# A change to a kernel

A Trainium2 kernel in raw Bass. Each change is traced through the code before it is run; then its result is given, and at the end why.

## The inputs

From the reference program:

~~~python
kernel_name = 'mk_pixart_seq_d2_seqx_r4_8d52cf'
~~~

The reference program's inputs, by name, type and shape:

~~~text
x: float32 [2, 1024, 256]
ctx_1024: float32 [2, 154, 256]
cond_1024: float32 [2, 256]
L0_xcond_Wq: float32 [256, 256]
L0_xcond_bq: float32 [256]
L0_xcond_Wkv: float32 [256, 512]
L0_xcond_bkv: float32 [512]
L0_xcond_Wp: float32 [256, 256]
L0_xcond_bp: float32 [256]
L0_xcond_Wss_q: float32 [256, 512]
L0_xcond_bss_q: float32 [512]
L0_xcond_Wss_kv: float32 [256, 512]
L0_xcond_bss_kv: float32 [512]
L1_xcond_ln_gamma: float32 [256]
L1_xcond_ln_beta: float32 [256]
L1_xcond_Wq: float32 [256, 256]
L1_xcond_Wk: float32 [256, 256]
L1_xcond_Wv: float32 [256, 256]
L1_xcond_router_W: float32 [768, 3]
L1_xcond_router_b: float32 [3]
L1_xcond_e_w1: float32 [3, 768, 512]
L1_xcond_e_b1: float32 [3, 512]
L1_xcond_e_w2: float32 [3, 512, 256]
L1_xcond_e_b2: float32 [3, 256]
L1_xcond_gate_w1: float32 [768, 256]
L1_xcond_gate_b1: float32 [256]
L1_xcond_gate_w2: float32 [256, 256]
L1_xcond_gate_b2: float32 [256]
L1_xcond_out_w: float32 [256, 256]
L1_xcond_out_b: float32 [256]
~~~

## The kernel

This version passes the check below. Parts that the changes do not touch are left out, as marked.

~~~python
from contextlib import ExitStack
import numpy as np
import concourse.bass as bass
from concourse import mybir
F32 = mybir.dt.float32
F32R = mybir.dt.float32r
I32 = mybir.dt.int32
ALU = mybir.AluOpType
ACT = mybir.ActivationFunctionType
AXX = mybir.AxisListType.X
P = 128
B, LQ, D = 2, 1024, 256
LK = 154
NH, DH = 16, 16
KC = D // P
CT = 512
NC = B * LQ // CT
CPB = NC // B
TJ = CT // P
GH = 4
NG = NH // GH
NU = NG + 1
GR = NC * NG
KP = 160
KT = LK - P
E, RH = 3, 512
HB = E * RH // P
GB = D // P
M1 = HB + GB
W1N = M1 * P
SC1 = LK + E
EPS = 1e-5
TAIL3 = 96
SM = {}
# ... lines 35 to 40 left out
SMW = _at
SHAPES = {
# ... lines 43 to 50 left out
def build(nc, dram, out):
    ctx = ExitStack()
    with ctx:
        def sem(name):
            return ctx.enter_context(nc.semaphore(name))
        def sb(name, shape, dt=F32, where=ctx):
            return where.enter_context(nc.sbuf_tensor(name, list(shape), dt))
        pair = ctx.enter_context(nc.psum_tensor("pair", [P, 2, 512], F32))
        bank = [ctx.enter_context(nc.psum_tensor(f"bank{i}", [P, 512], F32)) for i in range(6)]
        B_S, B_P, B_ST, B_U, B_TOK = [pair[:, i, :] for i in range(2)], bank[0:2], bank[2:4], bank[4], bank[5]
        B_Y, B_G, B_SC, B_H, B_F = B_S, bank[0], bank[1], bank[2:4], bank[4:6]
        SS_BANK = [B_U, B_P[1]]
        K_BANK = [B_ST[0], B_ST[1], B_P[0], B_P[1]]
        V_BANK = [B_U, B_TOK, B_ST[0], B_ST[1]]
        M_BANK = [B_TOK] * 4 + [(B_H[0], B_H[1], B_G)[n % 3] for n in range(8)]
# ... lines 66 to 83 left out
        kq = sb("kq", (P, KC, B, SC1))
# ... lines 85 to 92 left out
        def sm(name, i=0, n=1):
            return small[:, SM[name][0] + i:SM[name][0] + i + n]
# ... lines 95 to 110 left out
        KAW, KBW = GH * LK + P, GH * P + P
# ... lines 112 to 154 left out
        pe_ = sb("pe_", (P, 2, LK), F32, l1)
        nxf = sb("nxf", (P, KC, CT), F32, l1)
# ... lines 157 to 160 left out
        nmx = sb("nmx", (P, 2), F32, l1)
        sme = sb("sme", (P, 2), F32, l1)
        rec = sb("rec", (P, 2), F32, l1)
        lg = sb("lg", (P, TJ, E), F32, l1)
# ... lines 165 to 178 left out
        PE_PIECES = [("w1a", i) for i in range(4)] + [("ew2T", i) for i in range(3)]
# ... lines 180 to 193 left out
        l_r, l_t, nf_r, nh_r, nl_r = sem("l_ready"), sem("l_taken"), sem("nxf_ready"), sem("nxh_ready"), sem("nxl_ready")
        sc_d, nm1_r, e1_d, pn_r, w_t = sem("sc_done"), sem("nmx_ready"), sem("e1_done"), sem("pn_ready"), sem("w_taken")
        wh_r, w_r, lg_r, le_r, pr_r = sem("wh_ready"), sem("w_ready"), sem("lg_ready"), sem("le_ready"), sem("pr_ready")
        h_mm, h_r, g_mm, gz_r, th_r = sem("h_mm"), sem("h_ready"), sem("g_mm"), sem("gz_ready"), sem("th_ready")
        w2_r, hh_r, hl_r = sem("w2_split"), sem("hidden_hi"), sem("hidden_lo")
        y_mm, y_r, f_r, o_r = sem("y_mm"), sem("y_used"), sem("delta_ready"), sem("out_ready")
        rg_r, rs_r = sem("rsqrt_guess"), sem("rsqrt_ready")
        dch, pch = sem("vector_chain"), sem("pool_chain")
        OPS = [("pk", 0), ("v", 0), ("pk", 1), ("v", 1), ("kq", 0), ("b2", 0), ("kq", 1), ("b2", 1)]
        W2P = [[("w2", i, hf) for hf in range(2)] for i in range(3)]
        PREP = OPS + [("anchor", 0), ("mr", 0), ("anchor", 1), ("mr", 1), ("anchor", 2), ("cr",), ("anchor", 3),
                      *W2P[0], *W2P[1], *W2P[2]]
        PI = {t: n for n, t in enumerate(PREP)}
        def tile_steps(n):
            return ("uz", n), ("zt", n), ("wp", n)
        def l0_steps():
            yield ("proj", 0)
            for q in range(TJ):
                yield ("rows", 0, q)
                yield ("val", q)
            yield ("shift", 0)
            yield ("proj", 1)
            yield ("place", 1)
            prep = 0
            for g in range(GR):
                c, gi = divmod(g, NG)
                n, m = g + 1, g + 2
                fill = [()] * 6
                first = list(front1(0))
                if c > 0 and gi < 2:
                    fill = [(s,) for t in (0, 1) for s in tile_steps(TJ * (c - 1) + 2 * gi + t)]
                if c + 1 < NC:
                    if gi == 0:
                        fill[5] += (("stats", c + 1, 0),)
                    elif gi == 1:
                        fill[0] += (("stats", c + 1, 1),)
                        fill[1] += (("rsqrt", c + 1),)
                        fill[5] += (("norm", c + 1, 0),)
                    elif gi == 2:
                        fill[0] += (("xt", c + 1, 0), ("norm", c + 1, 1))
                        fill[1] += (("xt", c + 1, 1), ("split", c + 1, 0))
                        fill[2] += (("split", c + 1, 1),)
                if g == GR - 2:
                    fill[3] += tuple(first[0])
                    fill[5] += tuple(first[1])
                elif g == GR - 1:
                    for i in range(4):
                        fill[i] += tuple(first[2 + i])
                    fill[5] += tuple(first[6])
                for i in () if c and gi < 2 else (2, 5) if gi == 2 else (1, 3, 5):
                    if i == (5 if gi == 2 else 3) and c >= CPB:
                        fill[i] += (("m", 2 * (c - CPB) + gi - 2),)
                    elif prep < len(PREP):
                        fill[i] += (("prep", prep),)
                        prep += 1
                more = n < GR
                order = [("keys", g, 0), more and ("rows", n, 0), ("keys", g, 1), fill[0], ("keys", g, 2),
                         more and ("rows", n, 1), ("keys", g, 3), fill[1], ("keys", g, 4), more and ("rows", n, 2), fill[2]]
                if gi != 2:
                    order += [m < GR and ("proj", m), more and ("rows", n, 3), fill[3], ("av", g), fill[4]]
                else:
                    order += [more and ("rows", n, 3), fill[3], ("av", g), fill[4], m < GR and ("proj", m)]
                order += [more and ("shift", n), fill[5]]
                for step in order:
                    if step and isinstance(step[0], str):
                        yield step
                    elif step:
                        yield from step
            assert prep == len(PREP)
        MP = [(b, i) for b in (0, None, 1) for i in range(4)]
        NM0 = 4
        def m_hi(n):
            return n + 1 + min(max(n - 3, 0), 4)
        def front1(c):
            n = TJ * c
            yield (("ln_stats", c),)
            if c:
                yield ()
            yield (("ln", c, 0),)
            yield (("nxt", c, 0), ("ln", c, 1))
            yield (("nxt", c, 1),)
            yield (("nxf", c),)
            if c:
                yield ()
            yield (("score", n),)
            for j in range(TJ + 1):
                group = ()
                if j > 0:
                    group += (("wtr", n + j - 1),)
                if j < TJ:
                    group += (("weights", n + j),)
                if j + 1 < TJ:
                    group += (("score", n + j + 1),)
                yield group
            yield (("router", c),)
        def between_steps():
            first = iter(list(front1(0))[7:])
            tail = [s for j in range(TJ) for s in tile_steps(TJ * (NC - 1) + j)]
            for n in range(len(tail)):
                yield tail[n]
                if n < len(MP) - NM0:
                    yield ("m", NM0 + n)
                yield from next(first, ())
        def l1_steps():
            def products(c, m):
                yield ("part", c, m)
                if m % 4 == 3:
                    yield ("sum", c, m // 4)
            for c in range(NC):
                take = front1(c + 1) if c + 1 < NC else iter(())
                for i, m in enumerate(HORD):
                    yield ("hidden", c, m)
                    if m < HB:
                        yield ("hsplit", c, m)
                    if i > GB + 1:
                        yield from products(c, HORD[i - 2])
                    elif i < 2 and c:
                        yield from products(c - 1, HB - 2 + i)
                    if c and 2 <= i < 2 + TJ:
                        yield ("final", TJ * (c - 1) + i - 2)
                    if c == 0 and i < E:
                        yield ("w2_split", i)
                    if 3 <= i < 3 + TJ:
                        yield ("gate", TJ * c + i - 3)
                    yield from next(take, ())
            yield from products(NC - 1, HB - 2)
            yield from products(NC - 1, HB - 1)
            for j in range(TJ):
                yield ("final", TJ * (NC - 1) + j)
        LAST = TJ * (NC - 1)
        def tok_bank(n, step):
            return B_TOK if n < LAST else (B_TOK, B_U)[(3 * (n - LAST) + step) % 2]
        def feat(c):
            return [B_F[0][:, :], B_F[1][:, :]] if c else B_S
        HORD = [HB, HB + 1] + list(range(HB))
        def y_tile(j):
            return B_Y[j // 2][:, D * (j % 2):D * (j % 2) + D]
        def walk(steps, parts):
            for s in steps:
                if s[0] in parts:
                    parts[s[0]](*s[1:])
        block = ctx.enter_context(nc.Block())
        @block.sync
        def _(sp):
            def load(dst, name):
                sp.dma_start(dst, dram[name]).then_inc(ld[name], 16)
            load(small[:], "small")
            for half in (1, 0):
                sp.dma_start(wss[:, :, 4 * half:4 * half + 4, :], dram["wss"][:, :, 4 * half:4 * half + 4, :]).then_inc(ld_ss[half], 16)
                if half:
                    load(wk[:], "wk")
            load(wv[:], "wv")
            load(bv[:], "bv")
            load(wp[:], "wp")
            for c in range(1, NC):
                sp.dma_start(x[:, TJ * c:TJ * c + TJ, :], dram["x"][:, TJ * c:TJ * c + TJ, :]).then_inc(ld_x[c], 16)
            for n, (name, i) in enumerate(PE_PIECES):
                if n == 1:
                    sp.wait_ge(prep_r, len(OPS))
                    load(w1e[:], "w1e")
                if n:
                    pname, pi = PE_PIECES[n - 1]
                    sp.wait_ge(prep_mm, 1 + PI[("anchor", pi) if pname == "w1a" else ("w2", pi, 1)])
                w = min(512, SHAPES[name][2] - 512 * i)
                sp.dma_start(stage[0][:, :, 0:w], dram[name][:, :, 512 * i:512 * i + w]).then_inc(ld_a[n], 16)
            sp.wait_ge(x1_r, TJ * NC)
            load(gw2[:], "gw2")
            load(gb2[:], "gb2")
            for c in range(NC - 1):
                sp.wait_ge(o_r, TJ * c + TJ)
                sp.dma_start(out[:, TJ * c:TJ * c + TJ, :], x[:, TJ * c:TJ * c + TJ, :]).then_inc(stored, 16)
            for n in range(TJ * (NC - 1), TJ * NC):
                sp.wait_ge(o_r, n + 1)
                sp.dma_start(out[:, n, :], x[:, n, :]).then_inc(stored, 16)
            sp.wait_ge(stored, 16 * (NC - 1 + TJ))
        @block.gpsimd
        def _(pool):
            count = [0]
            def link(ins):
                count[0] += 1
                ins.then_inc(pch, 1)
                pool.wait_ge(pch, count[0])
# ... lines 376 to 403 left out
            def xb(c, half):
                if (c, half) == (0, 0):
                    pool.wait_ge(ld["bp"], 16)
                for j in (2 * half, 2 * half + 1):
                    n = TJ * c + j
                    pool.wait_ge(ln_r, n + 1)
                    g_.tensor_tensor(x[:, n, :], x[:, n, :], bp[:], ALU.add).then_inc(xb_r, 1)
            def newton(n):
                y, v, t = rs[:, 0, 0:TJ], rs[:, 1, 0:TJ], rs[:, 2, 0:TJ]
                pool.wait_ge(rg_r, n)
                for i in range(3):
                    link(g_.tensor_tensor(t, y, y, ALU.mult))
                    link(g_.tensor_tensor(t, t, v, ALU.mult))
                    link(g_.tensor_scalar(t, t, 1.5, None, ALU.subtract))
                    ins = g_.tensor_tensor(y, t, y, ALU.mult)
                    if i < 2:
                        link(ins)
                ins.then_inc(rs_r, 1)
            def piece(i):
                o = slice(256 * i, 256 * i + 256)
                pool.wait_ge(ld_b[i], 16)
                g_.tensor_copy(w1h[:, :, o], stage[1][:]).then_inc(w1_r, 1)
                pool.wait_ge(w1_r, 2 * i + 1)
                g_.tensor_tensor(w1l[:, :, o], stage[1][:], w1h[:, :, o], ALU.subtract).then_inc(w1_r, 1)
                if i + 1 < NW1:
                    pool.wait_ge(w1_r, 2 * i + 2)
                    pool.dma_start(stage[1][:], dram["w1n"][:, :, 256 * (i + 1):256 * (i + 2)]).then_inc(ld_b[i + 1], 16)
            def av(g):
                if g < NW1:
                    piece(g)
# ... lines 434 to 438 left out
            for b in range(B):
                pool.dma_start(mt[64:96, b, :], mt[32 * b:32 * b + 32, b, :]).then_inc(mt_r, 16)
            def hsplit(c, m):
                q = HB * c + m
                pool.wait_ge(hh_r, q + 1)
                g_.tensor_tensor(hs[:, q % 3, 1, :], hid[:, q % 2, :], hs[:, q % 3, 0, :], ALU.subtract).then_inc(hl_r, 1)
            def final(n):
                pool.wait_ge(f_r, n + 1)
                g_.tensor_tensor(x[:, n, :], x[:, n, :], acc[:, n % TJ, :], ALU.add).then_inc(o_r, 1)
            walk(l1_steps(), {"hsplit": hsplit, "final": final, "ln_stats": lambda c: newton(NC + c)})
        @block.scalar
        def _(act):
            def load(dst, name):
                act.dma_start(dst, dram[name]).then_inc(ld[name], 16)
# ... lines 453 to 456 left out
            A = nc.scalar.activation
# ... lines 458 to 473 left out
            def xt(c, half):
                b = c // CPB
                act.wait_ge(ln_t, 2 * c + half + 1)
                if c:
                    act.wait_ge(xl_r, 2 * (c - 1) + half + 1)
                o = 2 * P * half
                for k in range(KC):
                    A(xf[:, k, o:o + 2 * P], B_TOK[:, 2 * P * k:2 * P * k + 2 * P], ACT.Identity, bias=ssc[:, 2 + k, b:b + 1],
                      scale=ssc[:, k, b:b + 1]).then_inc(xf_r, 1)
# ... lines 483 to 485 left out
            for gi in range(NG):
                act.wait_ge(k_mm, gi + 1)
                A(kh[:, gi], K_BANK[gi][:, 0:B * KP].rearrange("p (b n) -> p b n", b=B), ACT.Identity,
                  bias=sm("bk", gi)).then_inc(kh_r, 1)
            def proj(g):
                act.wait_ge(pj_d, g + 1)
                if g >= 2:
                    act.wait_ge(st_d, (GH + 1) * (g - 1))
                A(qh[:, g % 2, :], B_P[g % 2][:, :], ACT.Identity, bias=sm("bq", g % NG)).then_inc(qh_r, 1)
            def keys(g, k):
                n = (GH + 1) * g + k
                act.wait_ge(st_d, n + 1)
                if k == 0 and g:
                    act.wait_ge(av_d, g)
                if n == 0:
                    act.wait_ge(v_r, 2 * B)
                A(pt[:, k, :], B_ST[n % 2][:, :], ACT.Exp, scale=DH ** -0.5).then_inc(ex_d, 1)
            def av(g):
                c = g // NG
                act.wait_ge(av_d, g + 1)
                if g == 0:
                    act.wait_ge(ka_r, B)
                if g >= NU:
                    act.wait_ge(uz_d, TJ * ((g - NU) // NG + 1))
                A(u[:, g % NU, :], B_U[:, :], ACT.Copy).then_inc(u_r, 1)
            def ztr(n):
                act.wait_ge(zt_d, n + 1)
                if n >= 2:
                    act.wait_ge(wp_d, n - 1)
                A(zt[:, n % 2, :, :], tok_bank(n, 1)[:, 0:D].rearrange("p (k n) -> p k n", k=KC), ACT.Copy).then_inc(zt_r, 1)
            def mpiece(n):
                b, i = MP[n]
                w = min(512, W1N - 512 * i)
                act.wait_ge(m_mm, n + 1)
                src = M_BANK[n]
                o = slice(512 * i, 512 * i + w)
                if b is None:
                    A(mt[0:32, 0, o], src[0:32, 0:w], ACT.Copy).then_inc(m_h, 1)
                    A(mt[32:64, 1, o], src[32:64, 0:w], ACT.Copy).then_inc(m_h, 1)
                else:
                    A(mh[:, b, o], src[:, 0:w], ACT.Copy).then_inc(m_h, 1)
            def nxf_(c):
                act.wait_ge(l_t, TJ * (c + 1))
                if c:
                    act.wait_ge(sc_d, TJ * c)
                for k in range(KC):
                    if c:
                        act.wait_ge(nl_r, KC * (c - 1) + k + 1)
                    A(nxf[:, k, :], feat(c)[k], ACT.Identity, bias=sm("beta", k), scale=sm("gamma", k)).then_inc(nf_r, 1)
            def score(n):
                act.wait_ge(nm1_r, n + 1)
                if n >= 2:
                    act.wait_ge(lg_r, n - 1)
                A(pe_[:, n % 2, :], B_SC[:, 0:LK], ACT.Exp, bias=nmx[:, n % 2:n % 2 + 1],
                  accum_out=sme[:, n % 2:n % 2 + 1]).then_inc(e1_d, 1)
            def router(c):
                act.wait_ge(w_t, TJ * (c + 1))
                if c == 0:
                    act.wait_ge(av_d, GR)
                if c >= 2:
                    act.wait_ge(h_mm, M1 * (c - 1))
                A(wh[:, c % 2, :], feat(c)[0][:, :], ACT.Copy).then_inc(wh_r, 1)
                A(wt[:, c % 2, :], feat(c)[1][0:TAIL3, :], ACT.Copy).then_inc(wh_r, 1)
                act.wait_ge(le_r, 2 * c + 1)
                A(le[:], lg[:], ACT.Exp).then_inc(le_r, 1)
            def hidden(c, m):
                n = M1 * c + HORD.index(m)
                act.wait_ge(h_mm, n + 1)
# ... lines 554 to 556 left out
                    dst = hg[:, m - HB, :]
                else:
                    q = HB * c + m
                    if q >= 2:
                        act.wait_ge(hl_r, q - 1)
                    dst = hid[:, q % 2, :]
                A(dst, B_H[n % 2][:, :], ACT.Silu, bias=ab1[:, m, c // CPB:c // CPB + 1]).then_inc(h_r, 1)
            def gate(n):
                act.wait_ge(gz_r, n + 1)
                if n >= TJ:
                    act.wait_ge(o_r, n - TJ + 1)
                A(th[:, n % TJ, :], gz[:, n % 2, :], ACT.Tanh, scale=0.5).then_inc(th_r, 1)
            first = {"m": mpiece, "nxf": nxf_, "score": score, "router": router}
            walk(l0_steps(), {"xt": xt, "proj": proj, "keys": keys, "av": av, "zt": ztr, **first})
            walk(between_steps(), {"zt": ztr, **first})
            walk(l1_steps(), {"nxf": nxf_, "score": score, "router": router, "hidden": hidden, "gate": gate})
        @block.vector
        def _(dve):
            V = nc.vector
            count = [0]
            def link(ins):
                count[0] += 1
                ins.then_inc(dch, 1)
                dve.wait_ge(dch, count[0])
            def stats(tiles):
                for t, src in tiles:
                    w = src.shape[0]
                    ins = V.bn_stats(st6[0:w, t, :], src)
                link(ins)
                for t, src in tiles:
                    w = src.shape[0]
                    ins = V.bn_aggr(mv[0:w, t, :], st6[0:w, t, :])
                link(ins)
            def guess(n=TJ):
                y, v, t = rs[:, 0, 0:n], rs[:, 1, 0:n], rs[:, 2, 0:n]
                link(V.tensor_scalar(v, mv[:, 0:n, 1], EPS, None, ALU.add))
                link(V.tensor_scalar(t.bitcast(I32), v.bitcast(I32), 1, None, ALU.logical_shift_right))
                V.tensor_scalar(y.bitcast(I32), t.bitcast(I32), -1.0, float(0x5F3759DF - 2 ** 31), ALU.mult, ALU.add)
                return V.tensor_scalar(v, v, 0.5, None, ALU.mult)
            def rsqrt(n=TJ):
                y, v, t = rs[:, 0, 0:n], rs[:, 1, 0:n], rs[:, 2, 0:n]
                link(guess(n))
                for _ in range(3):
                    link(V.tensor_tensor(t, y, y, ALU.mult))
                    link(V.tensor_tensor(t, t, v, ALU.mult))
                    link(V.scalar_tensor_tensor(y, t, 1.5, y, ALU.subtract, ALU.mult))
            def normalised(dst, t, src, rows=P):
                return V.tensor_scalar(dst, src, mv[0:rows, t, 0:1], rs[0:rows, 0, t:t + 1], ALU.subtract, ALU.mult)
            def norm(c, half):
                if c and half == 0:
                    dve.wait_ge(rs_r, c)
                for j in (2 * half, 2 * half + 1):
                    n = TJ * c + j
                    if n >= 2:
                        dve.wait_ge(ln_t, 2 * c + half)
                    normalised(lnt[:, j % 2, :], j, x[:, n, :]).then_inc(ln_r, 1)
            def xsplit(c, half):
                o = slice(2 * P * half, 2 * P * half + 2 * P)
                dve.wait_ge(xf_r, KC * (2 * c + half + 1))
                if c:
                    dve.wait_ge(pj_d, NG * c)
                V.tensor_copy(xh[:, :, o], xf[:, :, o]).then_inc(xh_r, 1)
                dve.wait_ge(xh_r, 2 * c + half + 1)
                V.tensor_tensor(xl[:, :, o], xf[:, :, o], xh[:, :, o], ALU.subtract).then_inc(xl_r, 1)
# ... lines 621 to 655 left out
            def place(b):
                for j in range(GH):
                    r = slice(32 * j, 32 * j + 32)
                    for dst, o, w in ((LK * j, 0, LK), (LK * GH + 32 * j, P, KT)):
                        ins = V.tensor_copy(ka[r, b, :, dst:dst + w], kg[r, :, b, o:o + w])
                ins.then_inc(ka_r, 1)
# ... lines 662 to 681 left out
            def chunk_stats(c, half):
                if half == 0:
                    dve.wait_ge(ld_x[c], 16)
                stats([(j, x[:, TJ * c + j, :]) for j in (2 * half, 2 * half + 1)])
            def chunk_rsqrt(c):
                guess().then_inc(rg_r, 1)
            def rows(g, q):
                n = TJ * g + q
                dve.wait_ge(s1_d, n + 1)
                if g >= 2:
                    dve.wait_ge(nm_d, g - 1)
                V.tensor_reduce(nm[:, g % 2, q, :].rearrange("p (h w) -> p h w", w=32)[:, :, DH:DH + 1],
                                pair[:, :, 0:2 * LK].rearrange("p s (a n) -> p s a n", a=2), AXX, ALU.max).then_inc(mx_d, 1)
            def shift(g):
                dve.wait_ge(nm_d, g + 1)
                dve.wait_ge(qh_r, g + 1)
                if g >= 2:
                    dve.wait_ge(st_d, (GH + 1) * (g - 1))
                V.scalar_tensor_tensor(ql[:, g % 2, :], B_P[g % 2][:, :], sm("bq", g % NG), qh[:, g % 2, :],
                                       ALU.add, ALU.subtract).then_inc(ql_r, 1)
            def uz(n):
                dve.wait_ge(uz_d, n + 1)
                heads = tok_bank(n, 0)[:, :].rearrange("p (h w) -> p h w", w=32)
                link(V.reciprocal(rz[:], heads[:, :, DH]))
                if n >= 2:
                    dve.wait_ge(zt_d, n - 1)
                V.tensor_tensor(z[:, n % 2, :].rearrange("p (h d) -> p h d", h=NH), heads[:, :, 0:DH],
                                rz[:].unsqueeze(2).broadcast_to([P, NH, DH]), ALU.mult).then_inc(z_r, 1)
            def wproj(n):
                dve.wait_ge(wp_d, n + 1)
                dve.wait_ge(xb_r, n + 1)
                V.tensor_tensor(x[:, n, :], tok_bank(n, 2)[:, 0:D], x[:, n, :], ALU.add).then_inc(x1_r, 1)
            def prep(n):
# ... lines 715 to 734 left out
                elif t[0] == "mr":
                    ins = V.tensor_copy(mr[:, t[1]], src[:, 0:E * LK].rearrange("p (e n) -> p e n", e=E))
                elif t[0] == "b2":
                    w = 2 - t[1]
# ... lines 739 to 744 left out
                ins.then_inc(prep_r, 1)
            def mpiece(n):
                b, i = MP[n]
                w = min(512, W1N - 512 * i)
                o = slice(512 * i, 512 * i + w)
                dve.wait_ge(m_h, m_hi(n))
                src = M_BANK[n]
                if b is None:
                    V.tensor_tensor(mt[32:64, 0, o], src[0:32, 0:w], mt[0:32, 0, o], ALU.subtract)
                    ins = V.tensor_tensor(mt[0:32, 1, o], src[32:64, 0:w], mt[32:64, 1, o], ALU.subtract)
                else:
                    ins = V.tensor_tensor(ml[:, b, o], src[:, 0:w], mh[:, b, o], ALU.subtract)
                ins.then_inc(m_l, 1)
            def ln_stats(c):
                dve.wait_ge(x1_r, TJ * (c + 1))
                stats([(j, x[:, TJ * c + j, :]) for j in range(TJ)])
                guess().then_inc(rg_r, 1)
            def ln(c, half):
                if c == 0 and half == 0:
                    dve.wait_ge(pj_d, GR)
                    dve.wait_ge(nm_d, GR)
                    link(V.memset(pn3[:], 0.0))
                if half == 0:
                    dve.wait_ge(rs_r, NC + c)
                for j in (2 * half, 2 * half + 1):
                    n = TJ * c + j
                    if n >= 2:
                        dve.wait_ge(l_t, n - 1)
                    normalised(lnt1[:, n % 2, :], j, x[:, n, :]).then_inc(l_r, 1)
            def nxsplit(c):
                for k in range(KC):
                    dve.wait_ge(nf_r, KC * c + k + 1)
                    if c >= 2:
                        dve.wait_ge(h_mm, M1 * (c - 1))
                    V.tensor_copy(nx[c % 2][:, 0, k, :], nxf[:, k, :]).then_inc(nh_r, 1)
                    dve.wait_ge(nh_r, KC * c + k + 1)
                    V.tensor_tensor(nx[c % 2][:, 1, k, :], nxf[:, k, :], nx[c % 2][:, 0, k, :], ALU.subtract).then_inc(nl_r, 1)
            def score(n):
                j = n % TJ
                dve.wait_ge(sc_d, n + 1)
                if j == 0 and n:
                    dve.wait_ge(le_r, 2 * (n // TJ))
                link(V.tensor_copy(lg[:, j, :], B_SC[:, LK:SC1]))
                V.tensor_reduce(nmx[:, n % 2:n % 2 + 1], B_SC[:, 0:LK], AXX, ALU.max, negate=True).then_inc(nm1_r, 1)
            def weights(n):
                j, b, i = n % TJ, n // TJ // CPB, n % 2
                dve.wait_ge(e1_d, n + 1)
                link(V.reciprocal(rec[:, i:i + 1], sme[:, i:i + 1]))
                if n >= 2:
                    dve.wait_ge(w_t, n - 1)
                link(V.tensor_scalar(pn[:, i, :], pe_[:, i, 0:P], rec[:, i:i + 1], None, ALU.mult))
                V.tensor_scalar(pn3[:, i, :, 0:KT], pe_[:, i, P:LK].unsqueeze(1).broadcast_to([P, 3, KT]),
                                rec[:, i:i + 1], None, ALU.mult).then_inc(pn_r, 1)
                for e in range(E):
                    ins = V.tensor_tensor_reduce(out=ttr[:], in0=pe_[:, i, :], in1=mr[:, b, e, :], scale=rec[:, i:i + 1],
                                                 scalar=0.0, op0=ALU.mult, op1=ALU.add, accum_out=lw[:, j, e:e + 1])
                    if e < E - 1:
                        link(ins)
                ins.then_inc(lg_r, 1)
            def router(c):
                b = c // CPB
                dve.wait_ge(wh_r, 2 * c + 1)
                V.tensor_tensor(wl[:, c % 2, :], feat(c)[0][:, :], wh[:, c % 2, :], ALU.subtract).then_inc(w_r, 1)
                dve.wait_ge(wh_r, 2 * c + 2)
                V.tensor_tensor(wt[64:96, c % 2, :], feat(c)[1][64:96, :], wt[64:96, c % 2, :], ALU.subtract).then_inc(w_r, 1)
                dve.wait_ge(lg_r, TJ * (c + 1))
                link(V.tensor_tensor(lg[:], lg[:], lw[:], ALU.add))
                link(V.tensor_tensor(lg[:], lg[:], cr[:, b, :].unsqueeze(1).broadcast_to([P, TJ, E]), ALU.add))
                link(V.tensor_reduce(lx[:], lg[:], AXX, ALU.max))
                V.tensor_tensor(lg[:], lg[:], lx[:].unsqueeze(2).broadcast_to([P, TJ, E]), ALU.subtract).then_inc(le_r, 1)
                dve.wait_ge(le_r, 2 * c + 2)
                link(V.tensor_reduce(lx[:], le[:], AXX, ALU.add))
                link(V.reciprocal(lx[:], lx[:]))
                V.scalar_tensor_tensor(pr[:, c % 2], le[:], 0.5, lx[:].unsqueeze(2).broadcast_to([P, TJ, E]),
                                       ALU.mult, ALU.mult).then_inc(pr_r, 1)
            def gate(n):
                if n == 0:
                    dve.wait_ge(ld["gb2"], 16)
                dve.wait_ge(g_mm, n + 1)
                if n >= 2:
                    dve.wait_ge(th_r, n - 1)
                V.tensor_tensor(gz[:, n % 2, :], B_G[:, 0:D], gb2[:], ALU.add).then_inc(gz_r, 1)
            def w2_split(e):
                o = slice(4 * e, 4 * e + 4)
                dve.wait_ge(x1_r, TJ * NC)
                V.tensor_copy(w2h[:, o, :], w2[:, o, :]).then_inc(w2_r, 1)
                dve.wait_ge(w2_r, 2 * e + 1)
                V.tensor_tensor(w2l[:, o, :], w2[:, o, :], w2h[:, o, :], ALU.subtract).then_inc(w2_r, 1)
            def hsplit(c, m):
                q = HB * c + m
                dve.wait_ge(h_r, M1 * c + HORD.index(m) + 1)
                if q >= 3:
                    dve.wait_ge(y_mm, q - 2)
                V.tensor_copy(hs[:, q % 3, 0, :], hid[:, q % 2, :]).then_inc(hh_r, 1)
            def expert_sum(c, e):
                for j in range(TJ):
                    p_ = pr[:, c % 2, j, e:e + 1]
                    if e == 0:
                        if c:
                            dve.wait_ge(o_r, TJ * (c - 1) + j + 1)
                        ins = V.tensor_scalar(acc[:, j, :], b2[:, e, :], p_, None, ALU.mult)
                    else:
                        ins = V.scalar_tensor_tensor(acc[:, j, :], b2[:, e, :], p_, acc[:, j, :], ALU.mult, ALU.add)
                link(ins)
                dve.wait_ge(y_mm, HB * c + 4 * e + 4)
                for j in range(TJ):
                    V.scalar_tensor_tensor(acc[:, j, :], y_tile(j), pr[:, c % 2, j, e:e + 1], acc[:, j, :],
                                           ALU.mult, ALU.add).then_inc(y_r, 1)
            def final(n):
                j = n % TJ
                dve.wait_ge(y_r, TJ * (E * (n // TJ) + E))
                dve.wait_ge(th_r, n + 1)
                V.scalar_tensor_tensor(acc[:, j, :], th[:, j, :], 1.0, acc[:, j, :], ALU.add, ALU.mult).then_inc(f_r, 1)
            front_parts = {"ln_stats": ln_stats, "ln": ln, "nxf": nxsplit, "score": score, "weights": weights,
                           "router": router}
            out_parts = {"uz": uz, "wp": wproj, "m": mpiece}
            walk(l0_steps(), {"val": val, "place": place, "stats": chunk_stats, "rsqrt": chunk_rsqrt, "norm": norm, "split": xsplit, "rows": rows, "shift": shift, "prep": prep,
                              **out_parts, **front_parts})
            walk(between_steps(), {**out_parts, **front_parts})
            walk(l1_steps(), {"gate": gate, "w2_split": w2_split, "hsplit": hsplit, "sum": expert_sum, "final": final, **front_parts})
        @block.tensor
        def _(pe):
            mm = nc.tensor.matmul
            def same(column):
                return column.broadcast_to([P, P])
            def passes(dst, terms, first=True, last=True, free=False):
                for i, (a, b_) in enumerate(terms):
                    ins = mm(dst, a, b_, start=first and i == 0, stop=last and i == len(terms) - 1,
                             skip_group_check=free)
                return ins
            def ss(half):
                for m in range(4 * half, 4 * half + 4):
                    ins = passes(SS_BANK[half][:, B * m:B * m + B], [(wss[:, k, m, :], csilu[:, k, :]) for k in range(KC)])
                ins.then_inc(ss_mm, 1)
            pe.wait_ge(ld_ss[1], 16)
# ... lines 880 to 889 left out
            def take_tok(freed, value):
                if tok[0] is not None:
                    pe.wait_ge(tok[0], tok[1])
                tok[0], tok[1] = freed, value
            def xt(c, half):
                take_tok(xf_r, KC * (2 * c + half + 1))
                for j in (2 * half, 2 * half + 1):
                    pe.wait_ge(ln_r, TJ * c + j + 1)
                    for k in range(KC):
                        ins = nc.tensor.transpose(B_TOK[:, 2 * P * k + P * (j % 2):2 * P * k + P * (j % 2) + P],
                                                  lnt[:, j % 2, P * k:P * k + P], ident[:])
                ins.then_inc(ln_t, 1)
# ... lines 902 to 906 left out
            for g in range(NG):
                passes(K_BANK[g][:, 0:B * KP],
                       [(wk[:, k, g, :], xkv[:, k, :, :].rearrange("p b n -> p (b n)")) for k in range(KC)]).then_inc(k_mm, 1)
                if g == 0:
# ... lines 911 to 924 left out
            def proj(g):
# ... lines 926 to 935 left out
                for k in range(KC):
                    terms += [(wqh[:, k, gi, :], h[:, k, :]), (wqh[:, k, gi, :], l[:, k, :]), (wql[:, k, gi, :], h[:, k, :])]
                passes(B_P[g % 2][:, :], terms, last=False, free=True).then_inc(pj_d, 1)
            def rows(g, q):
                c, gi = divmod(g, NG)
                n = TJ * g + q
                pe.wait_ge(qh_r, g + 1)
                if gi == 0 and q == 0 and c % CPB == 0:
                    pe.wait_ge(ka_r, c // CPB + 1)
                if n:
                    pe.wait_ge(mx_d, n)
                for s in range(2):
                    ins = mm(B_S[s][:, 0:2 * LK], qh[:, g % 2, P * q:P * q + P],
                             ka[:, c // CPB, gi, 2 * LK * s:2 * LK * (s + 1)], start=True, stop=True)
                ins.then_inc(s1_d, 1)
            def shift(g):
                pe.wait_ge(neg_r, 1)
                for q in range(TJ):
                    pe.wait_ge(mx_d, TJ * g + q + 1)
                    ins = mm(B_P[g % 2][:, P * q:P * q + P], nm[:, g % 2, q, :], negI[:], start=False, stop=q == TJ - 1,
                             skip_group_check=True)
                ins.then_inc(nm_d, 1)
            def keys(g, k):
# ... lines 959 to 970 left out
                else:
                    a, b_ = ka[:, b, gi, LK * GH:LK * GH + P], kb[:, b, gi, P * GH:P * GH + P]
                passes(B_ST[n % 2][:, :], [(a, qh[:, g % 2, :]), (b_, ql[:, g % 2, :])]).then_inc(st_d, 1)
            def av(g):
                c, gi = divmod(g, NG)
# ... lines 976 to 986 left out
                mm(B_U[:, :], vtail[:, b, gi, :], pt[:, GH, :], start=False, stop=True,
                   skip_group_check=True).then_inc(av_d, 1)
            def uz(n):
                c, j = divmod(n, TJ)
                pe.wait_ge(u_r, NG * (c + 1))
                if n <= LAST:
                    take_tok(z_r, n + 1)
                dst = tok_bank(n, 0)
                for gi in range(NG):
                    ins = nc.tensor.transpose(dst[:, P * gi:P * gi + P], u[:, (NG * c + gi) % NU, P * j:P * j + P], ident[:])
                ins.then_inc(uz_d, 1)
            def ztr(n):
                if n < LAST:
                    take_tok(zt_r, n + 1)
                else:
                    pe.wait_ge(z_r, n + 1)
                    pe.wait_ge(x1_r, n)
                dst = tok_bank(n, 1)
                for k in range(KC):
                    ins = nc.tensor.transpose(dst[:, P * k:P * k + P], z[:, n % 2, P * k:P * k + P], ident[:])
                ins.then_inc(zt_d, 1)
            def wproj(n):
                if n == 0:
                    pe.wait_ge(ld["wp"], 16)
                if n < LAST:
                    take_tok(x1_r, n + 1)
                else:
                    pe.wait_ge(zt_r, n + 1)
                passes(tok_bank(n, 2)[:, 0:D], [(zt[:, n % 2, k, :], wp[:, k, :]) for k in range(KC)]).then_inc(wp_d, 1)
            def prep(n):
                t = PREP[n]
# ... lines 1018 to 1040 left out
                elif t[0] == "kq":
                    pe.wait_ge(ld["pwqT"], 16)
                    ins = passes(bk_[:, 0:B * KP], [(pw[:, 0, k, P * t[1]:P * t[1] + P], pk[:, k].rearrange("p b n -> p (b n)"))
                                                    for k in range(KC)])
                elif t[0] == "mr":
                    for e in range(E):
                        ins = passes(bk_[:, LK * e:LK * e + LK], [(same(sm("rwe", E * k + e)), vf[:, k, t[1], 0:LK]) for k in range(KC)])
                elif t[0] == "b2":
                    pe.wait_ge(ld["outw"], 16)
                    for e in range(2 * t[1], min(2 * t[1] + 2, E)):
                        o = D * (e - 2 * t[1])
                        ins = passes(bk_[:, o:o + D], [(same(sm("eb2", E * k + e)), outw[:, k, :]) for k in range(KC)])
                else:
                    for b in range(B):
                        ins = passes(bk_[:, E * b:E * b + E], [(same(sm("cond", B * k + b)), sm("rwa", E * k, E)) for k in range(KC)])
                ins.then_inc(prep_mm, 1)
            def mpiece(n):
                b, i = MP[n]
                w = min(512, W1N - 512 * i)
# ... lines 1060 to 1071 left out
                rows_ = P if b is not None else 32 * B
                passes(src[0:rows_, 0:w],
                       [((vt[:, k].rearrange("p b n -> p (b n)") if b is None else vf[:, k, b, 0:P]),
                         w1e[:, k, 512 * i:512 * i + w]) for k in range(KC)]).then_inc(m_mm, 1)
            def nxt(c, half):
                if c and half == 0:
                    pe.wait_ge(w_r, 2 * c)
                    pe.wait_ge(x1_r, TJ * NC)
                elif half == 0:
                    pe.wait_ge(mx_d, TJ * GR)
                for j in (2 * half, 2 * half + 1):
                    n = TJ * c + j
                    pe.wait_ge(l_r, n + 1)
                    for k in range(KC):
                        ins = nc.tensor.transpose(feat(c)[k][:, P * j:P * j + P], lnt1[:, n % 2, P * k:P * k + P], ident[:])
                    ins.then_inc(l_t, 1)
            def score(n):
                c, j = divmod(n, TJ)
                pe.wait_ge(nf_r, KC * (c + 1))
                if n == 0:
                    pe.wait_ge(prep_r, len(OPS))
                    pe.wait_ge(ql_r, GR)
                if n:
                    pe.wait_ge(e1_d, n)
                passes(B_SC[:, 0:SC1], [(nxf[:, k, P * j:P * j + P], kq[:, k, c // CPB, :]) for k in range(KC)]).then_inc(sc_d, 1)
            def wtr(n):
                c, j = divmod(n, TJ)
                pe.wait_ge(pn_r, n + 1)
                nc.tensor.transpose(feat(c)[0][:, P * j:P * j + P], pn[:, n % 2, :], ident[:])
                nc.tensor.transpose(feat(c)[1][0:TAIL3, P * j:P * j + P], pn3[:, n % 2].rearrange("p a n -> p (a n)"),
                                    ident[:]).then_inc(w_t, 1)
            def hidden(c, m):
                n = M1 * c + HORD.index(m)
                b = c // CPB
                if n == 0:
                    pe.wait_ge(w1_r, 2 * NW1)
                if m == HB:
# ... lines 1109 to 1119 left out
                terms += [(mh[:, b, o], wh[:, c % 2, :]), (mh[:, b, o], wl[:, c % 2, :]), (ml[:, b, o], wh[:, c % 2, :]),
                          (mt[:, b, o], wt[:, c % 2, :])]
                passes(B_H[n % 2][:, :], terms).then_inc(h_mm, 1)
            def gate(n):
                c, j = divmod(n, TJ)
                if n == 0:
                    pe.wait_ge(ld["gw2"], 16)
                pe.wait_ge(h_r, M1 * c + GB)
                if n:
                    pe.wait_ge(gz_r, n)
                passes(B_G[:, 0:D], [(hg[:, k, P * j:P * j + P], gw2[:, k, :]) for k in range(KC)]).then_inc(g_mm, 1)
            def part(c, m):
                q = HB * c + m
# ... lines 1133 to 1136 left out
                for j in range(TJ):
                    if r == 0 and q and j % 2 == 0:
                        pe.wait_ge(y_r, TJ * (E * c + e - 1) + j + 2)
                    hi, lo = hs[:, q % 3, 0, P * j:P * j + P], hs[:, q % 3, 1, P * j:P * j + P]
                    ins = passes(y_tile(j), [(hi, w2h[:, m, :]), (lo, w2h[:, m, :]), (hi, w2l[:, m, :])],
                                 first=r == 0 and j % 2 == 0, last=r == 3, free=True)
                ins.then_inc(y_mm, 1)
            rows_parts = {"uz": uz, "zt": ztr, "wp": wproj, "m": mpiece}
            front_parts = {"nxt": nxt, "score": score, "wtr": wtr}
            walk(l0_steps(), {"xt": xt, "val": val, "proj": proj, "rows": rows, "shift": shift, "keys": keys, "av": av, "prep": prep,
                              **rows_parts, **front_parts})
            walk(between_steps(), {**rows_parts, **front_parts})
            walk(l1_steps(), {"nxt": nxt, "score": score, "wtr": wtr, "hidden": hidden, "gate": gate, "part": part})
# ... lines 1150 to 1191 left out
def kernel(**inputs):
    import concourse.bacc as bacc
    from concourse.bass_utils import run_bass_kernel_spmd
    nc = bacc.Bacc("TRN2", target_bir_lowering=False, num_devices=1)
    arrays = laid_out({k: np.asarray(v) for k, v in inputs.items()})
    dram = {n: nc.dram_tensor(f"in_{n}", s, F32, kind="ExternalInput").ap() for n, s in SHAPES.items()}
    out = nc.dram_tensor("out_x", SHAPES["x"], F32, kind="ExternalOutput").ap()
    build(nc, dram, out)
    r = run_bass_kernel_spmd(nc, [{f"in_{n}": a for n, a in arrays.items()}], core_ids=[0])
    return r.results[0]["out_x"].transpose(1, 0, 2).reshape(B, LQ, D)
~~~

## The check

Each version is built for the chip and then run in the instruction-level simulator with its race detector on. The run must end, and the outputs must be finite and agree with the reference within bounds. A version can fail by a data race, a semaphore race, a deadlock, NaN or inf, wrong values, a read of memory that it has not written, or a refusal by the build. The simulator fills memory that was never written with NaN and refuses most reads of bytes that still belong to an earlier tile.

## Change 1, to the kernel above

~~~diff
--- before.py
+++ after.py
@@ -237,9 +237,8 @@
                     fill[3] += tuple(first[0])
                     fill[5] += tuple(first[1])
                 elif g == GR - 1:
-                    for i in range(4):
-                        fill[i] += tuple(first[2 + i])
-                    fill[5] += tuple(first[6])
+                    for i, group in zip((0, 1, 3, 5), first[2:6]):
+                        fill[i] += tuple(group)
                 for i in () if c and gi < 2 else (2, 5) if gi == 2 else (1, 3, 5):
                     if i == (5 if gi == 2 else 3) and c >= CPB:
                         fill[i] += (("m", 2 * (c - CPB) + gi - 2),)
@@ -271,23 +270,19 @@
                 yield ()
             yield (("ln", c, 0),)
             yield (("nxt", c, 0), ("ln", c, 1))
-            yield (("nxt", c, 1),)
-            yield (("nxf", c),)
+            yield (("nxt", c, 1), ("nxf", c))
             if c:
                 yield ()
-            yield (("score", n),)
-            for j in range(TJ + 1):
-                group = ()
-                if j > 0:
-                    group += (("wtr", n + j - 1),)
-                if j < TJ:
-                    group += (("weights", n + j),)
-                if j + 1 < TJ:
-                    group += (("score", n + j + 1),)
-                yield group
-            yield (("router", c),)
+            yield (("score", n), ("score", n + 1))
+            yield (("exp", n), ("exp", n + 1))
+            yield (("weights", n), ("score", n + 2), ("score", n + 3))
+            yield (("wtr", n), ("weights", n + 1))
+            yield (("wtr", n + 1), ("exp", n + 2), ("exp", n + 3))
+            yield (("weights", n + 2),)
+            yield (("wtr", n + 2), ("weights", n + 3))
+            yield (("wtr", n + 3), ("router", c))
         def between_steps():
-            first = iter(list(front1(0))[7:])
+            first = iter(list(front1(0))[6:])
             tail = [s for j in range(TJ) for s in tile_steps(TJ * (NC - 1) + j)]
             for n in range(len(tail)):
                 yield tail[n]
@@ -297,6 +292,8 @@
         def l1_steps():
             def products(c, m):
                 yield ("part", c, m)
+                if m % 4 == 2:
+                    yield ("bias", c, m // 4)
                 if m % 4 == 3:
                     yield ("sum", c, m // 4)
             for c in range(NC):
@@ -532,11 +529,11 @@
                     if c:
                         act.wait_ge(nl_r, KC * (c - 1) + k + 1)
                     A(nxf[:, k, :], feat(c)[k], ACT.Identity, bias=sm("beta", k), scale=sm("gamma", k)).then_inc(nf_r, 1)
-            def score(n):
-                act.wait_ge(nm1_r, n + 1)
+            def exp(n):
+                act.wait_ge(nm1_r, n - n % 2 + 2)
                 if n >= 2:
                     act.wait_ge(lg_r, n - 1)
-                A(pe_[:, n % 2, :], B_SC[:, 0:LK], ACT.Exp, bias=nmx[:, n % 2:n % 2 + 1],
+                A(pe_[:, n % 2, :], B_SC[:, SC1 * (n % 2):SC1 * (n % 2) + LK], ACT.Exp, bias=nmx[:, n % 2:n % 2 + 1],
                   accum_out=sme[:, n % 2:n % 2 + 1]).then_inc(e1_d, 1)
             def router(c):
                 act.wait_ge(w_t, TJ * (c + 1))
@@ -566,10 +563,10 @@
                 if n >= TJ:
                     act.wait_ge(o_r, n - TJ + 1)
                 A(th[:, n % TJ, :], gz[:, n % 2, :], ACT.Tanh, scale=0.5).then_inc(th_r, 1)
-            first = {"m": mpiece, "nxf": nxf_, "score": score, "router": router}
+            first = {"m": mpiece, "nxf": nxf_, "exp": exp, "router": router}
             walk(l0_steps(), {"xt": xt, "proj": proj, "keys": keys, "av": av, "zt": ztr, **first})
             walk(between_steps(), {"zt": ztr, **first})
-            walk(l1_steps(), {"nxf": nxf_, "score": score, "router": router, "hidden": hidden, "gate": gate})
+            walk(l1_steps(), {"nxf": nxf_, "exp": exp, "router": router, "hidden": hidden, "gate": gate})
         @block.vector
         def _(dve):
             V = nc.vector
@@ -781,11 +778,12 @@
                     V.tensor_tensor(nx[c % 2][:, 1, k, :], nxf[:, k, :], nx[c % 2][:, 0, k, :], ALU.subtract).then_inc(nl_r, 1)
             def score(n):
                 j = n % TJ
-                dve.wait_ge(sc_d, n + 1)
+                dve.wait_ge(sc_d, n - n % 2 + 2)
                 if j == 0 and n:
                     dve.wait_ge(le_r, 2 * (n // TJ))
-                link(V.tensor_copy(lg[:, j, :], B_SC[:, LK:SC1]))
-                V.tensor_reduce(nmx[:, n % 2:n % 2 + 1], B_SC[:, 0:LK], AXX, ALU.max, negate=True).then_inc(nm1_r, 1)
+                o = SC1 * (n % 2)
+                link(V.tensor_copy(lg[:, j, :], B_SC[:, o + LK:o + SC1]))
+                V.tensor_reduce(nmx[:, n % 2:n % 2 + 1], B_SC[:, o:o + LK], AXX, ALU.max, negate=True).then_inc(nm1_r, 1)
             def weights(n):
                 j, b, i = n % TJ, n // TJ // CPB, n % 2
                 dve.wait_ge(e1_d, n + 1)
@@ -836,7 +834,7 @@
                 if q >= 3:
                     dve.wait_ge(y_mm, q - 2)
                 V.tensor_copy(hs[:, q % 3, 0, :], hid[:, q % 2, :]).then_inc(hh_r, 1)
-            def expert_sum(c, e):
+            def bias(c, e):
                 for j in range(TJ):
                     p_ = pr[:, c % 2, j, e:e + 1]
                     if e == 0:
@@ -846,6 +844,7 @@
                     else:
                         ins = V.scalar_tensor_tensor(acc[:, j, :], b2[:, e, :], p_, acc[:, j, :], ALU.mult, ALU.add)
                 link(ins)
+            def expert_sum(c, e):
                 dve.wait_ge(y_mm, HB * c + 4 * e + 4)
                 for j in range(TJ):
                     V.scalar_tensor_tensor(acc[:, j, :], y_tile(j), pr[:, c % 2, j, e:e + 1], acc[:, j, :],
@@ -861,7 +860,7 @@
             walk(l0_steps(), {"val": val, "place": place, "stats": chunk_stats, "rsqrt": chunk_rsqrt, "norm": norm, "split": xsplit, "rows": rows, "shift": shift, "prep": prep,
                               **out_parts, **front_parts})
             walk(between_steps(), {**out_parts, **front_parts})
-            walk(l1_steps(), {"gate": gate, "w2_split": w2_split, "hsplit": hsplit, "sum": expert_sum, "final": final, **front_parts})
+            walk(l1_steps(), {"gate": gate, "w2_split": w2_split, "hsplit": hsplit, "bias": bias, "sum": expert_sum, "final": final, **front_parts})
         @block.tensor
         def _(pe):
             mm = nc.tensor.matmul
@@ -1091,9 +1090,9 @@
                 if n == 0:
                     pe.wait_ge(prep_r, len(OPS))
                     pe.wait_ge(ql_r, GR)
-                if n:
-                    pe.wait_ge(e1_d, n)
-                passes(B_SC[:, 0:SC1], [(nxf[:, k, P * j:P * j + P], kq[:, k, c // CPB, :]) for k in range(KC)]).then_inc(sc_d, 1)
+                if n >= 2:
+                    pe.wait_ge(e1_d, n - n % 2)
+                passes(B_SC[:, SC1 * (n % 2):SC1 * (n % 2) + SC1], [(nxf[:, k, P * j:P * j + P], kq[:, k, c // CPB, :]) for k in range(KC)]).then_inc(sc_d, 1)
             def wtr(n):
                 c, j = divmod(n, TJ)
                 pe.wait_ge(pn_r, n + 1)
~~~

### Trace

1. The hunks, in order.
- `l0_steps`, `g == GR - 1`: `first[2:6]` goes into `fill[0,1,3,5]`.
- `front1`: `nxf` joins `nxt 1`; scores are issued in pairs; a new step `exp`; `router` joins the last `wtr`.
- `between_steps`: starts at `[6:]`.
- `products`: new step `bias` at `m % 4 == 2`.
- ACT `score` becomes `exp`: waits `nm1_r >= n - n%2 + 2`, reads `B_SC` at column `SC1*(n%2)`.
- DVE `score`: waits `sc_d >= n - n%2 + 2`, same offset, writes `lg`, `nmx`.
- DVE `expert_sum` splits into `bias` and `expert_sum` (`acc`, `pr`, `o_r`, `y_mm`).
- PE `score`: waits `e1_d >= n - n%2`, writes at the offset.

2. Group counts. For c=0 `front1` yields 13 groups: 0 ln_stats, 1 ln0, 2 nxt0+ln1, 3 nxt1+nxf, 4 score 0,1, 5 exp 0,1, 6 to 12 the rest. With GR=16, g=14 takes groups 0 and 1, g=15 takes 2 to 5, and `between_steps` takes 7 groups within 12 tail steps. For c>0 two empty groups make 15. `l1_steps` pulls one group per i over `len(HORD)` = HB+2 = 14 trips. Is the last group dropped? Recount for c>0: ln_stats, (), ln0, nxt0, nxt1+nxf, (), then 8 yields from `score` to `router`: 14. For c=0 that is 4+8 = 12, not 13, so `[6:]` holds 6 groups. All 14 are consumed; `router(c+1)` lands at i=13.

3. Shape. SC1=157, so the odd tile occupies columns 157 to 313 of the 512 in `B_SC = bank[1]`: one bank, fp32, element aligned. Tile n+1's `start=True` clears written-bits over the bank, but tile n's two-term group is already issued; the Trainium skill, PSUM, states that matmuls complete in program order and that only bits are cleared, not data. Tile n's values survive.

4. Bank sharing on `B_SC`. n=0,1: PE waits nothing on `e1_d`; DVE waits `sc_d >= 2` for both, so it reads after both groups. ACT waits `nm1_r >= 2`, after both reductions. n=2,3: PE waits `e1_d >= 2`. n=14,15: PE `e1_d >= 14`, DVE `sc_d >= 16`, ACT `nm1_r >= 16`; each counter reaches 16. The three engines take the bank in turn.

5. `bank[1]` is also `B_P[1]`. Score 0 sits in `fill[3]` of g=15 and waits `ql_r >= 16`. DVE `shift(15)` was issued at the end of g=14, after PE `shift(15)` (`nm_d >= 16`), and no `proj` follows since m ≥ GR. The bank is free and the wait can be met.

6. `nmx` reuse. DVE `score(2)` writes `nmx[:, 0]`, which `exp(0)` read; DVE `score(3)` writes `nmx[:, 1]`, read by `exp(1)`. Both wait `sc_d >= 4`, and PE 2,3 waited `e1_d >= 2`. Ordered through that chain.

7. `pe_`, `sme`, `pn`. `exp(2)` waits `lg_r >= 1` (weights 0 finished), `exp(3)` waits `lg_r >= 2`. DVE order is weights 0, score 2, score 3, weights 1, weights 2, weights 3. Does `exp(2)` need anything behind itself? It needs `nm1_r >= 4` and weights 0, both before `weights(2)`, which waits `e1_d >= 3`. `weights(2)` waits `w_t >= 1`; PE issues score 2,3, then `wtr(0)` needing `pn_r >= 1`. No cycle. `weights(0)` reads only SBUF while `exp(1)` may run on the other slot of `pe_` and `sme`.

8. `wtr` against `nxf`. PE `wtr` overwrites `feat(c)`, which ACT `nxf_` read; PE `score` waited `nf_r >= KC*(c+1)` earlier on the same queue. `nxf_(c)` waits `sc_d >= TJ*c`, and all scores of chunk c-1 precede it.

9. Chunk 0 positions in g=15. `nxt(0,0)` in `fill[0]` waits `mx_d >= 64`, reached in g=14, and `l_r`. `fill[1]`: PE `nxt(0,1)`; ACT `nxf_` after `keys(15,3)` waits `l_t >= 4`; PE issues `nxt(0,1)` before `keys(15,4)`, so it does not depend on ACT's later exp. DVE `ln(0,1)` waits `l_t >= 1, 2`, from `nxt(0,0)` in the same group. `nxf_` moves from `fill[2]` to `fill[1]`, ahead of `keys(15,4)`. `nxf` is in scope `l1`, whose overlap with layer-0 buffers is in left-out lines, as are the waits in `keys`. The printed guards in `ln(0,0)` (`pj_d >= GR`, `nm_d >= GR`) precede `l_r`, hence `l_t`, hence `nxf_`, at either position. `exp(0)` stays in `fill[5]`, after ACT `av(15)`, which waits `av_d >= 16`. PE score 0 waits `prep_r >= 8`, early in PREP.

10. Chunks c+1 in `l1_steps`. ln0 at i=2, nxt0 at i=3, nxt1+nxf at i=4 (nxf was i=5), scores at i=6, router at 13. PE `nxt(c+1,0)` waits `w_r >= 2(c+1)` from the previous router. DVE `nxsplit(c+1)` for c+1 ≥ 2 waits `h_mm >= 14c`, all of chunk c-1, long issued. ACT `nxf_` at i=4 waits `l_t`, with PE `nxt` queued after `hidden` i=4 and `part`; ACT's own `hidden` i=4 precedes it. At i=6 DVE waits for two scores; PE score for odd n needs only the previous pair's exps. DVE `score` at j=0 waits `le_r >= 2(c+1)`, so `lg` is free of the router's `Exp`. ACT `router` waits `w_t`, which needs `weights(n+3)` from i=12. Every wait points at earlier work.

11. `bias` placement. HORD[i] = i-2 for i ≥ 2, and `products(c, HORD[i-2])` for i > 3 gives m = i-4. Bias 0 at i=6, sum 0 at i=7, bias 1 at i=10, sum 1 at i=11; m=10 and 11 come at i=0,1 of chunk c+1: bias 2, sum 2. `final` of chunk c-1 runs at i=2..5, so `o_r >= TJ*(c-1)+j+1` in bias 0 is reachable at i=6. For the last chunk `products(3,10)` yields bias 2, `products(3,11)` sum 2, then the finals. The order of updates to `acc` is unchanged.

12. Read after write on `acc`. `bias(c,1)` reads `acc[:, j]` written by `sum(c,0)` on DVE, which increments `y_r` with no DVE wait on it. The Trainium skill, VectorE, warns that a same-engine read-after-write needs a semaphore or an intervening op. What orders them? Between i=7 and i=10 DVE runs `hsplit` and `weights`, whose `link` waits on a later DVE instruction's completion through `dch`: weights n at i=8, weights n+1 at i=9. For bias 2 at i=0 after sum 1 at i=11: weights n+2, n+3 and router links intervene. For c=3 `take` is empty, so no links lie between sum(3,0) at i=7 and bias(3,1) at i=10. Other chain: `hsplit(3,m)` at i=10 has m=8, q=44, waits `y_mm >= 42`, i.e. `part` q=41 (m=5) done. `part` m=4 has r=0 (r is set in left-out lines; `first=r == 0`) and waits `y_r >= TJ*(E*c+e-1)+j+2`: c=3, e=1, j=2 gives 40, all of sum(3,0) (4*10). So sum → PE → `hsplit` wait → bias. For bias(3,2) after i=13: `hsplit` m=11, q=47, waits `y_mm >= 45`, part q=44 (m=8, r=0), which waits `y_r >= 4*10+4 = 44`, the end of sum(3,1). Closed exactly. `link(ins)` at the end of `bias` orders it before `expert_sum`.

13. `pr` and `b2`. `pr[:, c%2]` is written by DVE `router(c)` with `pr_r`; bias(c,0) now precedes `hsplit` of i=7. Links of `ln_stats(c+1)` intervene for c<3. For c=3 `final` at i=2 waits `y_r >= 36`, incremented by sum(2,2), a later DVE instruction than router(3). `pr[:, c%2]` is rewritten at router(c+2), after bias(c,2). Bias 0 overwrites `acc` read by Pool `final`, guarded by `o_r`.

14. Weighing. No cycle, no illegal operand, no dropped group was found. The riskiest new accesses are the shared `B_SC` bank, closed by `dve.wait_ge(sc_d, n - n % 2 + 2)`, `act.wait_ge(nm1_r, n - n % 2 + 2)` and `pe.wait_ge(e1_d, n - n % 2)`, and `bias(3,2)` reading `acc`, closed by `dve.wait_ge(y_mm, q - 2)`. The residual risk is a race through the `l1` overlap. The forecast is a pass.

Verdict before the run: it passes the check (chance of passing: 82 in 100).

### Result

The version passed the check.

## Why change 1 passed

A near version failed with a data race:

~~~text
PsumBankConflict: PSUM bank conflict (core 0): DVE READ(bank1) and the earlier PE WRITE(bank1) both use PSUM bank 3, partitions 0-31, and nothing orders them: the earlier instruction is PE instruction #793 and engine DVE is only synchronized with PE instructions through #791.
Prior Instruction I-4152 :  PE Matmult out=[dt.float32@bank1_set+157:[[512, 128], [1, 157]]] in=[dt.float32@kq_set+314:[[628, 128], [1, 157]], dt.float32@nxf_set+640:[[1024, 128], [1, 128]]] start_tensor_calc=False stop_tensor_calc=True tile_size=(128, 128) tile_position=(0, 0)  update:S[sc_done]++1
[cut]
~~~

From that version to this one:

~~~diff
--- before.py
+++ after.py
@@ -531,5 +531,5 @@
                     A(nxf[:, k, :], feat(c)[k], ACT.Identity, bias=sm("beta", k), scale=sm("gamma", k)).then_inc(nf_r, 1)
             def exp(n):
-                act.wait_ge(nm1_r, n + 1)
+                act.wait_ge(nm1_r, n - n % 2 + 2)
                 if n >= 2:
                     act.wait_ge(lg_r, n - 1)
@@ -779,5 +779,5 @@
             def score(n):
                 j = n % TJ
-                dve.wait_ge(sc_d, n + 1)
+                dve.wait_ge(sc_d, n - n % 2 + 2)
                 if j == 0 and n:
                     dve.wait_ge(le_r, 2 * (n // TJ))
~~~

The weakest place is `B_SC`: two score tiles now share one PSUM bank, at columns 0 to 156 and 157 to 313. The rule comes from the Trainium skill, PSUM: two engines on one bank and quadrant collide even at disjoint columns, so the guard goes by bank. `dve.wait_ge(sc_d, n - n % 2 + 2)` holds DVE until both tiles of a pair are written: 2 for n=0,1, 16 for n=14,15. `act.wait_ge(nm1_r, n - n % 2 + 2)` holds ACT until both reductions finish, and `pe.wait_ge(e1_d, n - n % 2)` holds the next pair until both exps finish.

The near version kept `dve.wait_ge(sc_d, n + 1)`. For even n, DVE read `bank1` after one tile while PE, with no wait on DVE between the two tiles, wrote the other. The message shows that write: I-4152 at `bank1_set+157`, `stop_tensor_calc=True`, unordered, with DVE synchronized only through #791, two PE instructions before #793. `nxf_set+640` is 512+128, so k=1, j=1; likely n=1 against DVE `score(0)`. In the original kernel `n + 1` sufficed because `pe.wait_ge(e1_d, n)` held each tile until the previous exp. The ACT wait `n + 1` would let `exp(0)` overlap DVE `score(1)` on the bank (not run alone). The simulator pass settles nothing about the chip.

The trace in hindsight. The forecast was right. Step 4 decided it: the three waits hand `B_SC` to PE, DVE and ACT in turn. Step 2's "yields 13 groups" and "make 15" are false; the counts are 12 and 14, corrected within the step. Step 9's "`exp(0)` stays in `fill[5]`" is false: the original ran that Exp as ACT `score(0)` in `fill[3]`, so it moves to `fill[5]`; the new position is stated correctly. Step 10's "odd n needs only the previous pair's exps" omits `pe.wait_ge(nf_r, KC * (c + 1))`. Step 9 rested on left-out lines (the `l1` overlap, `keys`), and step 12 on the left-out definition of `r`. The run found no race there, which settles both doubts for the simulator.

To carry over. When a change packs two tiles into one PSUM bank and issues them as a pair, check that each engine's wait counts the whole pair, not its own tile, since the guard goes by bank and quadrant rather than by address.
